# A change to a kernel

A Trainium2 kernel in raw Bass. Each change is traced through the code before it is run; then its result is given, and at the end why.

## The inputs

From the reference program:

~~~python
kernel_name = 'mk_metaformer_d2_conv_nhwc128_r2_41f5a6'
~~~

The reference program's inputs, by name, type and shape:

~~~text
x: float32 [1, 256, 256, 64]
L0_conv_mask: float32 [1, 256, 256]
L0_conv_ln_in_w: float32 [64]
L0_conv_ln_in_b: float32 [64]
L0_conv_w_ap: float32 [64, 64]
L0_conv_b_ap: float32 [64]
L0_conv_w_ag: float32 [64, 64]
L0_conv_b_ag: float32 [64]
L0_conv_w_bp: float32 [64, 64]
L0_conv_b_bp: float32 [64]
L0_conv_w_bg: float32 [64, 64]
L0_conv_b_bg: float32 [64]
L0_conv_ln_out_w: float32 [64]
L0_conv_ln_out_b: float32 [64]
L0_conv_w_z: float32 [64, 64]
L0_conv_b_z: float32 [64]
L0_conv_w_g: float32 [64, 64]
L0_conv_b_g: float32 [64]
L0_ffn_W: float32 [64, 64]
L0_ffn_V: float32 [64, 64]
L0_ffn_gamma: float32 [64]
L0_ffn_beta: float32 [64]
L1_conv_mask: float32 [1, 256, 256]
L1_conv_w_ap: float32 [64, 64]
L1_conv_b_ap: float32 [64]
L1_conv_w_ag: float32 [64, 64]
L1_conv_b_ag: float32 [64]
L1_conv_w_bp: float32 [64, 64]
L1_conv_b_bp: float32 [64]
L1_conv_w_bg: float32 [64, 64]
L1_conv_b_bg: float32 [64]
L1_conv_w_g: float32 [64, 64]
L1_conv_b_g: float32 [64]
L1_conv_w_z: float32 [64, 64]
L1_conv_b_z: float32 [64]
L1_conv_ln_in_w: float32 [64]
L1_conv_ln_in_b: float32 [64]
L1_conv_ln_out_w: float32 [64]
L1_conv_ln_out_b: float32 [64]
L1_ffn_router_w: float32 [64, 8]
L1_ffn_router_b: float32 [8]
L1_ffn_expert_w: float32 [8, 64, 64]
L1_ffn_expert_b: float32 [8, 64]
~~~

## The kernel

This version passes the check below. Parts that the changes do not touch are left out, as marked.

~~~python
from contextlib import ExitStack
import numpy as np
import concourse.bass as bass
from concourse import mybir
F32 = mybir.dt.float32
BF16 = mybir.dt.bfloat16
I32 = mybir.dt.int32
ALU = mybir.AluOpType
ACT = mybir.ActivationFunctionType
AX = mybir.AxisListType
P = 128
N = 256
C = 64
H = 2
R = 4
G = N // R
BLK = 32
NB = N // BLK
RB = NB // H
CH = 2
YROWS = 2 * R
YB = N // YROWS
E = 8
class Scope(ExitStack):
# ... lines 25 to 27 left out
    def sb(self, name, shape, dt=F32):
        return self.enter_context(self.nc.sbuf_tensor(f"{self.tag}_{name}", shape, dt))
    def ps(self, name, shape=(P, 512), dt=F32):
        return self.enter_context(self.nc.psum_tensor(f"{self.tag}_{name}", list(shape), dt))
    def sem(self, name):
        self.sems.append(self.nc.alloc_semaphore(f"{self.tag}_{name}"))
        return self.sems[-1]
# ... lines 35 to 39 left out
def over(ap, n):
    return ap.unsqueeze(len(ap.shape)).to_broadcast(list(ap.shape) + [n])
def constants(nc, ident, ones3, numbers):
    with Scope(nc, "cst") as m:
        made, rows_made = m.sem("made"), m.sem("rows_made")
        with nc.Block() as block:
            @block.vector
            def _(dve):
                dve.memset(ones3[:], 0.0).then_inc(rows_made, 1)
                dve.wait_ge(rows_made, 1)
                for q in range(3):
                    dve.memset(ones3[32 * q:32 * q + 1, :], 1.0).then_inc(rows_made, 1)
            @block.gpsimd
            def _(pool):
                pool.memset(ident[:], 0.0).then_inc(made, 1)
                pool.memset(numbers[:, 0:1], -0.5).then_inc(made, 1)
                pool.memset(numbers[:, 1:2], 1.0).then_inc(made, 1)
                pool.memset(numbers[:, 2:3], 1.5).then_inc(made, 1)
                pool.wait_ge(made, 4)
                pool.affine_select(out=ident[:], in_=ident[:], compare_op=ALU.not_equal, fill=1.0, base=0,
                                   pattern=[[-1, P]], channel_multiplier=1).then_inc(made, 1)
def center_weights(nc, tag, weights, ident, banks, biases=None):
    with Scope(nc, tag) as m:
        center = m.sb("center", [P, P])
        deal = m.sb("deal", [P, P]) if biases else None
        pc = banks
        step, centered = m.sem("step"), m.sem("centered")
        cuts = [(w, bias, at, min(at + 512, w.shape[1])) for w, bias in zip(weights, biases or weights)
                for at in range(0, w.shape[1], 512)]
        with nc.Block() as block:
            @block.vector
            def _(dve):
                if biases:
                    dve.memset(deal[:], 0.0)
                dve.memset(center[:], 0.0).then_inc(step, 1)
                dve.wait_ge(step, 1)
                for h in range(H):
                    if biases:
                        dve.memset(deal[32 * h:32 * h + 1, h * C:(h + 1) * C], 1.0 / C)
                    ins = dve.memset(center[h * C:(h + 1) * C, h * C:(h + 1) * C], -1.0 / C)
                ins.then_inc(step, 1)
                dve.wait_ge(step, 2)
                dve.tensor_tensor(center[:], center[:], ident[:], ALU.add).then_inc(step, 1)
                for n, (w, bias, a, b) in enumerate(cuts):
                    dve.wait_ge(centered, n + 1)
                    dve.tensor_copy(w[:, a:b], pc[n % 2][:, 0:b - a]).then_inc(step, 1)
            @block.tensor
            def _(pe):
                for n, (w, bias, a, b) in enumerate(cuts):
                    pe.wait_ge(step, 3 + max(n - 1, 0))
                    ins = pe.matmul(pc[n % 2][:, 0:b - a], center[:], w[:, a:b], start=True, stop=not biases)
# ... lines 91 to 167 stand in the diff
    scale, eps = kind
    stats = [m.sb(f"ln_stats{q}", [P, tiles // 2, 2, 3]) for q in range(2)]
    var = [m.sb(f"ln_var{q}", [P, tiles]) for q in range(2)]
    rstd = [m.sb(f"ln_rstd{q}", [P, tiles]) for q in range(2)]
    counted, var_made, known, scaled = (m.sem(n) for n in ("ln_counted", "ln_var_made", "ln_known", "ln_scaled"))
    def take_stats(dve, q, pairs, first):
        for k, pair in enumerate(pairs):
            ins = dve.bn_stats(stats[q][:, first + k].rearrange("p t s -> p (t s)"), pair.rearrange("p t c -> p c t"))
        if first + len(pairs) == tiles // 2:
            ins.then_inc(counted, 1)
    def finish_variances(dve, n, q):
        dve.wait_ge(counted, n + 1)
        dve.tensor_scalar(var[q][:].rearrange("p (k t) -> p k t", t=2), stats[q][:, :, :, 2], scale / C, eps,
                          ALU.mult, ALU.add).then_inc(var_made, 1)
    def find_variances(dve, n, q, pairs):
        take_stats(dve, q, pairs, 0)
        finish_variances(dve, n, q)
    def find_scales(pool, n, q):
        pool.wait_ge(var_made, n + 1)
        pool.tensor_tensor(rstd[q][:], var[q][:], numbers[:, 0:1].to_broadcast([P, tiles]), ALU.pow
                           ).then_inc(scaled if shifts else known, 1)
        if shifts:
            pool.wait_ge(scaled, n + 1)
            pool.tensor_tensor(shifts[q][:].rearrange("p (k t) -> p k t", t=2), stats[q][:, :, :, 1],
                               rstd[q][:].rearrange("p (k t) -> p k t", t=2), ALU.mult).then_inc(known, 1)
# ... lines 193 to 201 left out
        self.turn, self.base, self.looped, self.body = turn, base, looped, body
# ... lines 203 to 216 left out
def unit_steps(eng, step, first, last, head, tail, body=8):
# ... lines 218 to 225 left out
def fold_weights(nc, tag, packed, cols, weight, bank):
    with Scope(nc, tag) as m:
        pack = m.sb("pack", [P, P + 2 + cols])
        fold = m.sb("fold", [P, P])
        loaded, made, folded = m.sem("loaded"), m.sem("made"), m.sem("folded")
        with nc.Block() as block:
            @block.sync
            def _(sp):
                sp.dma_start(pack[:], packed).then_inc(loaded, 16)
            @block.vector
            def _(dve):
                dve.wait_ge(loaded, 16)
                dve.tensor_scalar(fold[:], pack[:, 0:P], pack[:, P:P + 1], pack[:, P + 1:P + 2], ALU.mult, ALU.add
                                  ).then_inc(made, 1)
                dve.wait_ge(folded, 1)
                dve.tensor_scalar(weight, bank[:, 0:cols], 1.0 / C, None, ALU.mult).then_inc(made, 1)
            @block.tensor
            def _(pe):
                pe.wait_ge(made, 1)
                pe.matmul(bank[:, 0:cols], fold[:], pack[:, P + 2:], start=True, stop=True).then_inc(folded, 1)
MAGIC = 0x5f3759df - (1 << 22) - (1 << 31)
def conv_project(nc, tag, x, mask, packed, a_res, b_dram, gate_dram, ident, numbers, parts=None):
    KINDS = 5
    COLS = KINDS * C
    HALF = P // 2
    CHUNKS = C // CH
    PIECES = 4
    PIECE = CHUNKS // PIECES
    PER = BLK // R
    B_STORED = 16 * H * PIECES
    T = H * R
    SCALE, EPS = DOUBLE
    with Scope(nc, tag) as m:
        weight = m.sb("weight", [P, COLS])
        tp = m.ps("tp")
# ... lines 261 to 268 left out
        stats = [m.sb(f"stats{q}", [P, 4, T, 3]) for q in range(2)]
        half_var = [m.sb(f"half_var{q}", [P, 4, T]) for q in range(2)]
        shifted = m.sb("shifted", [P, 4 * T], I32)
        guess = m.sb("guess", [P, 4 * T], I32)
        root = m.sb("root", [P, 4, T])
        rstd = [m.sb(f"rstd{q}", [P, 4, T]) for q in range(2)]
# ... lines 275 to 278 left out
        x_in = [m.sem(f"x_in{q}") for q in range(8)]
# ... lines 280 to 282 left out
        y_in, y_turned, summed = m.sem("y_in"), m.sem("y_turned"), m.sem("summed")
        counted, guessed, refined, scaled = (m.sem(n) for n in ("counted", "guessed", "refined", "scaled"))
        xn_act, xn_pool, xt_made, zt_made = (m.sem(n) for n in ("xn_act", "xn_pool", "xt_made", "zt_made"))
        v_made, sig_made, prod_made, masked, seen = (
            m.sem(n) for n in ("v_made", "sig_made", "prod_made", "masked", "seen"))
        REFINES = 14
        FIRST, LAST = -10, G + 4
# ... lines 290 to 294 left out
        def slot(u, i):
            return (u.n * R + i) % 3
        with nc.Block() as block:
# ... lines 298 to 478 left out
            def _(act):
                def normalise(u, part):
# ... lines 481 to 487 left out
                    for i in range(part * R // 2, (part + 1) * R // 2):
                        ins = act.activation(xn[u.mod(2)][:, i, 0, :], xs[u.mod(8)][:, 0, i, :], ACT.Identity,
                                             scale=rstd[q][:, k, i * H:i * H + 1], bias=lift[q][:, k, i * H:i * H + 1])
# ... lines 491 to 519 left out
            def _(pe):
                def turn_y(u):
# ... lines 522 to 525 left out
                    if (u - 1).real:
                        pe.wait_ge(summed, u.n)
# ... lines 528 to 530 left out
                def flip(u):
# ... lines 532 to 541 left out
                def project(u, i):
                    if not u.real:
                        return
                    if i == 0:
                        pe.wait_ge(zt_made, u.n + 1)
                        pe.sem_inc(seen, 1)
                    row = u.n * R + i
                    if row >= 3:
                        pe.wait_ge(prod_made, row - 2)
                        pe.sem_inc(seen, 1)
                    for h in range(H):
                        half = slice(h * HALF, (h + 1) * HALF)
                        pe.matmul(pv[slot(u, i)][:, h, 0:COLS], zt[u.mod(2)][half, i * P:(i + 1) * P], weight[half, :],
                                  start=True, stop=True).then_inc(v_made, 1)
                def step(s):
                    project(s, 0)
                    turn_y(s + 8)
                    project(s, 1)
                    flip(s + 1)
# ... lines 561 to 754 stand in the diff
        average = m.sb("average", [P, P])
        gamma_col, beta_col = m.sb("gamma", [P, 1]), m.sb("beta", [P, 1])
        xs = [m.sb(f"x{q}", [P, H, R, C]) for q in range(4)]
        xn = [m.sb(f"xn{q}", [P, R, H, C]) for q in range(2)]
        zt = [m.sb(f"zt{q}", [P, R * P]) for q in range(2)]
        find_variances, find_scales, rstd, known, (take_stats, finish_variances) = layer_norm(m, H * R, PLAIN, numbers)
        batch = m.sb("batch", [P, G, 6])
        moments = m.sb("moments", [P, 2])
        means, diff, var = m.sb("means", [P, 1]), m.sb("diff", [P, 1]), m.sb("var", [P, 1])
        inv = m.sb("inv", [P, 1])
        tp = [m.ps(f"tp{q}") for q in range(2)]
        po = [m.ps(f"po{q}") for q in range(2)]
        pm = m.ps("pm")
        pm2 = m.ps("pm2")
        x_in = [m.sem(f"x_in{q}") for q in range(4)]
        w_in, zeroed, w_made = m.sem("w_in"), m.sem("zeroed"), m.sem("w_made")
        xn_made, xt_made, zt_made, o_made, wx_made, counted = (
            m.sem(n) for n in ("xn_made", "xt_made", "zt_made", "o_made", "wx_made", "counted"))
        end = m.sem("end")
        inv_made = m.sem("inv_made")
        averaged = m.sem("averaged")
        with nc.Block() as block:
            @block.sync
            def _(sp):
                sp.wait_ge(zeroed, 1)
                for h in range(H):
                    sp.dma_start(weight[h * C:(h + 1) * C, h * C:(h + 1) * C], w_t).then_inc(w_in, 16)
                    sp.dma_start(gamma_col[h * C:(h + 1) * C, :], gamma.unsqueeze(1)).then_inc(w_in, 16)
                    sp.dma_start(beta_col[h * C:(h + 1) * C, :], beta.unsqueeze(1)).then_inc(w_in, 16)
                sp.wait_ge(w_in, 16 * 3 * H)
            @block.vector
            def _(dve):
                dve.memset(weight[:], 0.0).then_inc(zeroed, 1)
        center_weights(nc, tag + "c", [weight[:]], ident, po)
        with nc.Block() as block:
            @block.sync
            def _(sp):
                sp.sem_inc(xn_made, 4)
                with sp.Fori(0, G // 4) as t:
                    for j in range(4):
                        n = t * 4 + j
                        sp.wait_ge(xn_made, n + 1)
                        sp.dma_start(xs[j][:], x[:, :, bass.ds(n * R, R), :]).then_inc(x_in[j], 16)
            @block.vector
            def _(dve):
                at = 0
                for a in range(H):
                    for b in range(H):
                        cols = average[:, a * C:(a + 1) * C]
# ... lines 804 to 810 left out
                def measure(n, t, j):
                    dve.wait_ge(x_in[j], 16 * (t + 1))
                    take_stats(dve, j % 2, [xs[j][:, h, i:i + 2, :] for h in range(H) for i in range(0, R, 2)], 0)
# ... lines 814 to 818 left out
                def count(u):
# ... lines 820 to 855 left out
            def _(pool):
                find_scales(pool, 0, 0)
                find_scales(pool, 1, 1)
                find_scales(pool, 2, 0)
                def unit(u, t, j, ahead):
                    if ahead > 2:
                        find_scales(pool, u + 3, (j + 3) % 2)
                quads(pool, unit)
                pool.wait_ge(end, 2 * H + 6)
                pool.tensor_tensor(inv[:], inv[:], numbers[:, 0:1], ALU.pow).then_inc(inv_made, 1)
            @block.tensor
            def _(pe):
                def flip(n, q):
                    pe.wait_ge(xn_made, n + 5)
                    for i in range(R):
                        ins = pe.transpose(tp[q][:, i * P:(i + 1) * P], xn[q][:, i].rearrange("p h c -> p (h c)"),
                                           ident[:])
                    ins.then_inc(xt_made, 1)
# ... lines 874 to 902 left out
def scan(nc, tag, v_t, wx, scale, shift, y_dram):
    STEPS = 64
    SH = P // STEPS
    CHUNKS = N * H * SH
    WARM = 16
    NY = 8
# ... lines 909 to 921 left out
        pc = m.ps("count")
        v_in, zeroed, started, product, summed, y_made, ends_made, check, counted, again_made = (
            m.sem(n) for n in ("v_in", "zeroed", "started", "product", "summed", "y_made", "ends_made", "check",
                               "counted", "again_made"))
        seen = m.sem("seen")
        CHECKS = 5
        stored = [m.sem(f"stored{q}") for q in range(2)]
# ... lines 929 to 940 left out
        def sweeps(eng, run, sets_flag=False):
# ... lines 942 to 1063 left out
def experts(nc, tag, x, packed, selector, out, ident, numbers):
    T = H * R
    EP = E // 2
    F16 = mybir.dt.float16
    HALF = P // 2
    with Scope(nc, tag) as m:
        pack = m.sb("pack", list(packed.shape))
        cut = {}
        at = 0
        for name, width in EXPERT_PACK:
# ... lines 1074 to 1079 left out
        rest = [m.sb(f"rest{q}", [P, H, R, C]) for q in range(4)]
# ... lines 1081 to 1085 left out
        stats = [m.sb(f"stats{q}", [P, T, 3]) for q in range(2)]
        var = [m.sb(f"var{q}", [P, T]) for q in range(2)]
        rstd = [m.sb(f"rstd{q}", [P, T]) for q in range(2)]
# ... lines 1089 to 1091 left out
        below = m.sb("below", [P, T4, E])
        first = m.sb("first", [P, T4, E])
# ... lines 1094 to 1102 left out
        tp = m.ps("tp")
        rt = m.ps("routing")
        po = m.ps("po")
        tb = m.ps("tb")
        pb = [m.ps(f"spread{q}") for q in range(4)]
        loaded, folded, weights_made = (m.sem(n) for n in ("loaded", "folded", "weights_made"))
        with nc.Block() as block:
            @block.sync
            def _(sp):
                sp.dma_start(pack[:], packed).then_inc(loaded, 16)
                sp.dma_start(select[:].rearrange("p h e c -> p (h e c)"), selector).then_inc(loaded, 16)
            @block.tensor
            def _(pe):
                pe.wait_ge(loaded, 32)
                pe.matmul(pb[0][:, 0:EP * C], cut["center"], cut["expert"], start=True, stop=False)
                pe.matmul(pb[0][:, 0:EP * C], cut["deal"], cut["expert_bias"], start=False, stop=True)
                pe.matmul(pb[1][:, 0:H * E], cut["center"], cut["router"], start=True, stop=False)
                pe.matmul(pb[1][:, 0:H * E], cut["deal"], cut["router_bias"], start=False, stop=True
                          ).then_inc(folded, 1)
            @block.vector
            def _(dve):
                dve.wait_ge(folded, 1)
                dve.tensor_copy(expert[:].rearrange("p e c -> p (e c)"), pb[0][:, 0:EP * C]).then_inc(weights_made, 1)
                dve.tensor_copy(router[:], pb[1][:, 0:H * E]).then_inc(weights_made, 1)
        x_in = [m.sem(f"x_in{q}") for q in range(4)]
        rest_in = [m.sem(f"rest_in{q}") for q in range(4)]
        stored = [m.sem(f"stored{q}") for q in range(4)]
        doubled = [m.sem(f"doubled{q}") for q in range(8)]
        counted, var_made, scaled, multiplied, known, xn_made, xt_made, zt_made, l_made, l_copied = (
            m.sem(n) for n in ("counted", "var_made", "scaled", "multiplied", "known", "xn_made", "xt_made", "zt_made", "l_made", "l_copied"))
# ... lines 1133 to 1136 left out
        e_made, y_copied, y_turned, out_made, seen = (
            m.sem(n) for n in ("e_made", "y_copied", "y_turned", "out_made", "seen"))
        RANK_STEPS, WEIGH_STEPS = 8, 6
        DVE_BLOCKS = 8
        FIRST, LAST, HEAD, TAIL = -12, G + 1, 14, 16
# ... lines 1142 to 1147 left out
        with nc.Block() as block:
# ... lines 1149 to 1389 left out
                def store(u):
                    if not u.real:
                        return
                    act.wait_ge(out_made, u.n + 1)
                    act.dma_start(out[:, :, row_block(u), :], rest[u.mod(4)][:]).then_inc(stored[u.mod(4)], 16)
# ... lines 1395 to 1409 left out
            def _(pe):
# ... lines 1411 to 1441 left out
                def spread_out(u, p):
# ... lines 1443 to 1450 left out
                    rows = wt16[(u.base // 4) % 2][:, u.mod(4) * P:(u.mod(4) + 1) * P]
# ... lines 1452 to 1497 left out
EXPERT_PACK = [("center", P), ("deal", P), ("expert", E // 2 * C), ("router", H * E), ("expert_bias", E // 2 * C),
               ("router_bias", H * E), ("rank", E), ("lower", 1), ("far", 1)]
def pack_experts(router_w, router_b, expert_w, expert_b):
    eye = np.eye(H, dtype=np.float32)
    ones = np.ones((C, C), np.float32)
    part = {
# ... lines 1504 to 1518 left out
    packed = np.concatenate([part[name] for name, _ in EXPERT_PACK], 1)
    row = np.arange(P)
    pick_h, pick_e = row % 16 // E, row % E
    h, e, half = np.arange(H)[:, None, None], 2 * np.arange(E // 2)[None, :, None], (np.arange(P) // C)[None, None, :]
    selector = (pick_h[:, None, None, None] == h) & (pick_e[:, None, None, None] == e + half)
    return packed, selector.reshape(P, -1).astype(np.float16)
def pack_conv(w):
    names = ("ag", "bg", "g", "ap", "bp")
    packed = np.zeros((P, P + 2 + 5 * C), np.float32)
    packed[0:C, 0:P] = np.tile(C * np.eye(C, dtype=np.float32) - 1.0, (1, 2))
    packed[0:C, P] = w["ln_in_w"]
    packed[0:C, P + 1] = w["ln_in_b"]
    packed[C, P + 1] = 1.0
# ... lines 1532 to 1539 stand in the diff
    b_dram = scratch("b_scratch", [H, C // CH, P, H, RB, BLK, CH])
    gate_dram = scratch("gate_scratch", [P, H, N, C])
    t0 = scratch("after_conv0", [P, H, N, C])
    y_dram = scratch("scan_scratch", [P, YB, P, YROWS])
    t1 = scratch("after_scan", [P, H, N, C])
    t2 = scratch("after_conv1", [P, H, N, C])
    with ExitStack() as s:
        ident = s.enter_context(nc.sbuf_tensor("ident", [P, P], F32))
        ones3 = s.enter_context(nc.sbuf_tensor("ones3", [P, P], BF16))
# ... lines 1549 to 1559 stand in the diff
                    scan_input(nc, "si", t0, a["L0_ffn_W_t"], a["L0_ffn_gamma"], a["L0_ffn_beta"], wx, scale, shift,
                               ident, numbers)
                    scan(nc, "sc", a["L0_ffn_V_t"], wx, scale, shift, y_dram)
        experts(nc, "ex", t2, a["expert_pack"], a["expert_select"], out, ident, numbers)
def kernel(**inputs):
    import concourse.bacc as bacc
    from concourse.bass_utils import run_bass_kernel_spmd
    arrays = {}
    for name, value in inputs.items():
        v = np.asarray(value)
        if name == "x":
            v = v.reshape(N, H, P, C).transpose(2, 1, 0, 3)
        elif name.endswith("_mask"):
# ... lines 1573 to 1581 stand in the diff
    nc = bacc.Bacc("TRN2", target_bir_lowering=False, num_devices=1)
    aps = {k: nc.dram_tensor("in_" + k, v.shape, mybir.dt.from_np(v.dtype), kind="ExternalInput").ap()
           for k, v in arrays.items()}
    out = nc.dram_tensor("out_0", (P, H, N, C), F32, kind="ExternalOutput").ap()
    build(nc, aps, out)
    r = run_bass_kernel_spmd(nc, [{"in_" + k: v for k, v in arrays.items()}], core_ids=[0])
    return r.results[0]["out_0"].transpose(2, 1, 0, 3).reshape(1, N, N, C)
~~~

## The check

Each version is built for the chip and then run in the instruction-level simulator with its race detector on. The run must end, and the outputs must be finite and agree with the reference within bounds. A version can fail by a data race, a semaphore race, a deadlock, NaN or inf, wrong values, a read of memory that it has not written, or a refusal by the build. The simulator fills memory that was never written with NaN and refuses most reads of bytes that still belong to an earlier tile.

## Change 1, to the kernel above

~~~diff
--- before.py
+++ after.py
@@ -91,77 +91,6 @@
                     if biases:
                         ins = pe.matmul(pc[n % 2][:, 0:b - a], deal[:], bias[:, a:b], start=False, stop=True)
                     ins.then_inc(centered, 1)
-def prepare_weights(nc, tag, weight, bias3, blocks, gain, offset, ident):
-    width = len(blocks) * H * C
-    with Scope(nc, tag) as m:
-        gain_col = m.sb("gain_col", [P, 1])
-        offset_col = m.sb("offset_col", [P, 1])
-        offset_rows = m.sb("offset_rows", [P, P])
-        bias_rows = m.sb("bias_rows", [P, width])
-        part = [m.sb(f"part{q}", [P, width], BF16) for q in range(3 if bias3 is not None else 0)]
-        folded = [m.ps(f"folded{q}") for q in range(2)]
-        zeroed, loaded, rows, summed, step = (m.sem(n) for n in ("zeroed", "loaded", "rows", "summed", "step"))
-        n_loads = len(blocks) * (H + 1) + 2 * H
-        cuts = [(at, min(at + 512, width)) for at in range(0, width, 512)]
-        with nc.Block() as block:
-            @block.sync
-            def _(sp):
-                sp.wait_ge(zeroed, 3)
-                for k, (matrix, bias) in enumerate(blocks):
-                    for h in range(H):
-                        at = (k * H + h) * C
-                        sp.dma_start(weight[h * C:(h + 1) * C, at:at + C], matrix).then_inc(loaded, 16)
-                    at = k * H * C
-                    sp.dma_start(bias_rows[0:65:32, at:at + H * C].rearrange("q (h c) -> q h c", h=H),
-                                 bias.unsqueeze(0).unsqueeze(0).to_broadcast([3, H, C])).then_inc(loaded, 16)
-                for h in range(H):
-                    sp.dma_start(gain_col[h * C:(h + 1) * C, :], gain.unsqueeze(1)).then_inc(loaded, 16)
-                    sp.dma_start(offset_col[h * C:(h + 1) * C, :], offset.unsqueeze(1)).then_inc(loaded, 16)
-            @block.tensor
-            def _(pe):
-                pe.wait_ge(rows, 1)
-                for q, (a, b) in enumerate(cuts):
-                    pe.matmul(folded[q][:, 0:b - a], offset_rows[:], weight[:, a:b],
-                              start=True, stop=True).then_inc(summed, 1)
-            @block.vector
-            def _(dve):
-                dve.memset(weight[:], 0.0).then_inc(zeroed, 1)
-                dve.memset(bias_rows[:], 0.0).then_inc(zeroed, 1)
-                dve.memset(offset_rows[:], 0.0).then_inc(zeroed, 1)
-                if bias3 is not None:
-                    dve.memset(bias3[:], 0.0).then_inc(step, 1)
-                dve.wait_ge(loaded, 16 * n_loads)
-                dve.wait_ge(zeroed, 3)
-                for q in range(3):
-                    ins = dve.tensor_copy(offset_rows[:, 32 * q:32 * q + 1], offset_col[:])
-                ins.then_inc(rows, 1)
-                dve.wait_ge(summed, len(cuts))
-                for q, (a, b) in enumerate(cuts):
-                    ins = dve.tensor_tensor(bias_rows[:, a:b], bias_rows[:, a:b], folded[q][:, 0:b - a], ALU.add)
-                ins.then_inc(step, 1)
-                dve.tensor_scalar(weight[:], weight[:], gain_col[:], None, ALU.mult).then_inc(step, 1)
-                if bias3 is None:
-                    dve.wait_ge(step, 2)
-                    columns = bias_rows[:].rearrange("p (k h c) -> p k h c", h=H, c=C)
-                    for h in range(H):
-                        dve.memset(columns[32 * h:32 * h + 1, :, 1 - h, :], 0.0)
-                    return
-                at = 3
-                dve.wait_ge(step, at)
-                for q in range(3):
-                    dve.tensor_copy(part[q][:], bias_rows[:]).then_inc(step, 1)
-                    at += 1
-                    dve.wait_ge(step, at)
-                    if q < 2:
-                        dve.tensor_tensor(bias_rows[:], bias_rows[:], part[q][:], ALU.subtract).then_inc(step, 1)
-                        at += 1
-                        dve.wait_ge(step, at)
-                cols = bias3.shape[1]
-                for q in range(3):
-                    ins = dve.tensor_copy(bias3[32 * q:32 * q + 32, :], part[q][32 * q:32 * q + 32, 0:cols])
-                ins.then_inc(step, 1)
-        center_weights(nc, tag + "c", [weight[:]], ident, folded,
-                       [bias_rows[:]] if bias3 is None else None)
 PLAIN = (1.0, 1e-5)
 DOUBLE = (1.0 + 1e-5, 1e-11)
 def layer_norm(m, tiles, kind, numbers, shifts=None):
@@ -561,194 +490,284 @@
                     project(s, 2)
                     project(s, 3)
                 run(pe, step)
-def conv_combine(nc, tag, x, w, a_res, b_dram, gate_dram, out, ident, ones3, numbers):
-    TI = P
-    TILES = [(h, ih) for h in range(H) for ih in range(N // TI)]
-    STEPS = 16
-    SR = TI // STEPS
-    SC = C // STEPS
-    SUBS = SC // CH
-    BUFS = 3
-    TURN = 2 * BUFS
+def newton(pool, numbers, guess, half_var, root, rstd, done, base):
+    three_halves = numbers[:, 2:3].to_broadcast(list(rstd.shape))
+    for k in range(3):
+        was = guess if k == 0 else rstd
+        for j, (out, a, b, op) in enumerate([(root, was, was, ALU.mult), (root, root, half_var, ALU.mult),
+                                             (root, root, three_halves, ALU.subtract), (rstd, was, root, ALU.mult)]):
+            if j or k:
+                pool.wait_ge(done, base + 4 * k + j)
+            pool.tensor_tensor(out, a, b, op).then_inc(done, 1)
+def conv_combine(nc, tag, x, packed, a_res, b_dram, gate_dram, out, ident, ones3, numbers):
+    CHUNKS = C // CH
+    SR = 8
+    STEPS = N // SR
     PAIRS = SR // 2
-    ROUNDS = len(TILES) + 1
-    last_step = len(TILES) * STEPS - 1
+    QUAD = 4 * SR
+    LAST = H * STEPS
+    ROOTS = 12
+    LEAD = 6
+    SAFE = STEPS - 4
     rows = [t.rearrange("p h i c -> p (h i) c") for t in (x, gate_dram, out)]
     with Scope(nc, tag) as m:
         weight = m.sb("weight", [P, H * C])
         bias3 = m.sb("bias3", [P, C], BF16)
-        prepare_weights(nc, tag + "p", weight, bias3, [(w["w_z"], w["b_z"])], w["ln_out_w"], w["ln_out_b"], ident)
-        ptile = [m.sb(f"p{q}", [P, TI, C]) for q in range(2)]
-        bch = [m.sb(f"bch{q}", [P, H, P, CH]) for q in range(BUFS)]
-        gs = [m.sb(f"g{q}", [P, SR, C]) for q in range(2)]
-        pn = m.sb("pn", [P, SR, C])
-        pt = m.sb("pt", [P, PAIRS * P])
-        find_variances, find_scales, rstd, known, _ = layer_norm(m, SR, PLAIN, numbers)
-        psum = [m.ps(f"sum{q}") for q in range(2)]
+        po = [m.ps(f"po{q}") for q in range(2)]
+        fold_projection(nc, tag + "w", packed, weight, bias3, po)
+        ptile = m.sb("p", [P, N, C])
+        room = [m.sb(f"room{q}", [P, 512]) for q in range(6)]
+        stats = m.sb("stats", [P, 4, SR, 3])
+        half_var = m.sb("half_var", [P, QUAD])
+        shifted = m.sb("shifted", [P, QUAD], I32)
+        guess = m.sb("guess", [P, QUAD], I32)
+        root = m.sb("root", [P, QUAD])
+        rstd = [m.sb(f"rstd{q}", [P, 4, SR]) for q in range(2)]
+        psum = [m.ps(f"sum{q}") for q in range(3)]
         tp = [m.ps(f"tp{q}") for q in range(2)]
-        po = [m.ps(f"po{q}") for q in range(2)]
-        b_in = [m.sem(f"b_in{j}") for j in range(BUFS)]
+        gs = room[4:6]
+        b_in = [m.sem(f"b_in{q}") for q in range(6)]
+        x_in = [m.sem(f"x_in{q}") for q in range(4)]
+        g_in = [m.sem(f"g_in{q}") for q in range(2)]
         chunk_used, p_made = m.sem("chunk_used"), m.sem("p_made")
-        x_in = [m.sem(f"x_in{q}") for q in range(2)]
-        g_in = [m.sem(f"g_in{q}") for q in range(2)]
-        pn_made, pt_made, pt_copied, o_made, gated, added, stored = (
-            m.sem(n) for n in ("pn_made", "pt_made", "pt_copied", "o_made", "gated", "added", "stored"))
-        def rounds(eng, body):
-            for r in range(ROUNDS):
-                for q in range(2):
-                    body(r, 0, q, q == 0, False, (0, (r * STEPS + q) * SUBS))
-                with eng.Fori(0, (STEPS - 4) // TURN) as turn:
-                    for k in range(TURN):
-                        body(r, turn * BUFS + (1 + k // 2), k % 2, False, False, (turn, (r * STEPS + 2 + k) * SUBS))
-                for q in range(2):
-                    body(r, STEPS // 2 - 1, q, False, q == 1, (0, ((r + 1) * STEPS - 2 + q) * SUBS))
-        def chunk(at, j):
-            turn, number = at
-            return (number + j) % BUFS, turn * (TURN * SUBS // BUFS) + (number + j) // BUFS
-        def now(part, r, t, q):
-            if r > 0:
-                half = t + (r - 1) * (STEPS // 2)
-                part(half * 2 + q, half, q, r - 1)
-        def behind(part, r, t, q, first):
-            if r > 0 and not (r == 1 and first):
-                half = t + (r - 1) * (STEPS // 2) - (1 - q)
-                part(half * 2 + 1 - q, half, 1 - q, r - 2 if first else r - 1)
-        def before(part, r, t, q, last):
-            if r == 1 and isinstance(t, int) and t == 0 and q == 0:
-                part(0, 0, 0, 0)
-            if r > 0 and not (r == ROUNDS - 1 and last):
-                half = t + (r - 1) * (STEPS // 2) + q
-                part(half * 2 + 1 - q, half, 1 - q, r if last else r - 1)
-        def at_end(part):
-            part(last_step, last_step // 2, 1, len(TILES) - 1)
-        def slot(n, tile, i=None):
-            at = (n - tile * STEPS) * SR
-            return bass.ds(at, SR) if i is None else bass.ds(at + i, 2)
+        counted, guessed, refined = m.sem("counted"), m.sem("guessed"), m.sem("refined")
+        pn_made, flipped, pt_copied, o_made, gated, added = (
+            m.sem(n) for n in ("pn_made", "flipped", "pt_copied", "o_made", "gated", "added"))
+        stored_early, stored_late, stored, seen = (
+            m.sem(n) for n in ("stored_early", "stored_late", "stored", "seen"))
+        def buffer(k):
+            if k < CHUNKS:
+                return k % 6, k // 6, k - 6
+            t = k - CHUNKS
+            q = t % 2
+            first_half = len(range(q, CHUNKS, 6))
+            return q, first_half + t // 2, k - 2 if t >= 2 else max(range(q, CHUNKS, 6))
+        def pn(n):
+            return room[2 if n < STEPS or n % 2 == 0 else 0][:].rearrange("p (i c) -> p i c", c=C)
+        def pt(n):
+            return room[3 if n < STEPS or n % 2 == 0 else 1]
+        def spare(n):
+            return 1 if n <= STEPS else 2
+        def p_rows(n, i, count):
+            at = n % STEPS * SR + i
+            if n < STEPS:
+                return ptile[:, at:at + count, :]
+            return a_res[:, 0, :, at:at + count].rearrange("p c i -> p i c")
+        def x_rows(n):
+            return ptile[:, n % STEPS * SR:(n % STEPS + 1) * SR, :]
         with nc.Block() as block:
             @block.sync
             def _(sp):
-                sp.sem_inc(chunk_used, BUFS)
-                def body(r, t, q, first, last, at):
-                    if r < len(TILES):
-                        for j in range(SUBS):
-                            s = t * 2 + q
-                            buf, _ = chunk(at, j)
-                            sp.wait_ge(chunk_used, (s + r * STEPS) * SUBS + j + 1)
-                            sp.dma_start(bch[buf][:].rearrange("p k j c -> p (k j c)"),
-                                         b_dram[TILES[r][0], bass.ds(s * SUBS + j, 1)]
-                                         .rearrange("n p k b j c -> p (n k b j c)")).then_inc(b_in[buf], 16)
-                rounds(sp, body)
+                def load_b(k):
+                    q, _, last = buffer(k)
+                    if last >= 0:
+                        sp.wait_ge(chunk_used, last + 1)
+                    sp.dma_start(room[q][:], b_dram[k // CHUNKS, k % CHUNKS].rearrange("p k b j c -> p (k b j c)")
+                                 ).then_inc(b_in[q], 16)
+                def load_x(n):
+                    if n < STEPS:
+                        sp.wait_ge(pn_made, n + 1)
+                    elif n % STEPS < SAFE:
+                        sp.wait_ge(stored_early, 16 * SAFE)
+                    else:
+                        sp.wait_ge(stored_late, 16 * (STEPS - SAFE))
+                    if n >= 4:
+                        sp.sem_inc(seen, 1)
+                        sp.wait_ge(added, n - 3)
+                        sp.sem_inc(seen, 1)
+                    sp.dma_start(x_rows(n), rows[0][:, n * SR:(n + 1) * SR, :]).then_inc(x_in[n % 4], 16)
+                for k in range(CHUNKS + 2):
+                    load_b(k)
+                for n in range(STEPS):
+                    load_x(n)
+                    if n + 2 < CHUNKS:
+                        load_b(CHUNKS + n + 2)
+                for n in range(STEPS, LAST):
+                    load_x(n)
             @block.tensor
             def _(pe):
-                pe.sem_inc(pt_made, 1)
-                def add_up(r, s, q, chunks):
-                    _, ih = TILES[r]
-                    n = s + r * STEPS
-                    pe.wait_ge(p_made, n + 1)
-                    for j in range(SUBS):
-                        buf, before_it = chunk(chunks, j)
-                        pe.wait_ge(b_in[buf], (before_it + 1) * 16)
-                        for c in range(CH):
-                            at = (j * CH + c) * TI
-                            for k in range(H):
-                                ins = pe.matmul(psum[q][:, at:at + TI], bch[buf][:, k, :, c],
-                                                a_res[:, k, bass.ds(s * SC + j * CH + c, 1), ih * TI:(ih + 1) * TI],
-                                                start=k == 0, stop=k == H - 1)
-                        ins.then_inc(chunk_used, 1)
-                def flip(n, half, q, tile):
+                def add_up(k):
+                    q, before_it, _ = buffer(k)
+                    b = room[q][:].rearrange("p (k j c) -> p k j c", k=H, c=CH)
+                    pe.wait_ge(b_in[q], (before_it + 1) * 16)
+                    if k >= 3:
+                        pe.wait_ge(p_made, k - 2)
+                    for c in range(CH):
+                        for half in range(H):
+                            ins = pe.matmul(psum[k % 3][:, c * N:(c + 1) * N], b[:, half, :, c],
+                                            a_res[:, half, k % CHUNKS * CH + c, :], start=half == 0, stop=half == H - 1)
+                    ins.then_inc(chunk_used, 1)
+                def flip(n):
                     pe.wait_ge(pn_made, n + 1)
+                    if n >= 2:
+                        pe.wait_ge(pt_copied, n - 1)
                     for j in range(PAIRS):
-                        ins = pe.transpose(tp[q][:, j * P:(j + 1) * P],
-                                           pn[:, 2 * j:2 * j + 2, :].rearrange("p i c -> p (i c)"), ident[:])
-                    ins.then_inc(pt_made, 1)
-                def project(n, half, q, tile):
+                        ins = pe.transpose(tp[n % 2][:, j * P:(j + 1) * P],
+                                           pn(n)[:, 2 * j:2 * j + 2, :].rearrange("p i c -> p (i c)"), ident[:])
+                    ins.then_inc(flipped, 1)
+                def project(n):
                     pe.wait_ge(pt_copied, n + 1)
-                    pe.wait_ge(gated, n + 1)
-                    pe.matmul(po[q][:], ones3[:], bias3[:].unsqueeze(1).to_broadcast([P, SR, C]),
+                    if n >= 2:
+                        pe.wait_ge(gated, n - 1)
+                    pe.matmul(po[n % 2][:], ones3[:], bias3[:].unsqueeze(1).to_broadcast([P, SR, C]),
                               start=True, stop=True)
                     for j in range(PAIRS):
-                        ins = pe.matmul(po[q][:, j * 2 * C:(j + 1) * 2 * C], pt[:, j * P:(j + 1) * P], weight[:],
+                        ins = pe.matmul(po[n % 2][:, j * 2 * C:(j + 1) * 2 * C], pt(n)[:, j * P:(j + 1) * P], weight[:],
                                         start=False, stop=True, skip_group_check=True)
                     ins.then_inc(o_made, 1)
-                def body(r, t, q, first, last, at):
-                    if r < len(TILES):
-                        add_up(r, t * 2 + q, q, at)
-                    behind(project, r, t, q, first)
-                    now(flip, r, t, q)
-                rounds(pe, body)
-                at_end(project)
+                for k in range(CHUNKS):
+                    add_up(k)
+                for n in range(STEPS):
+                    add_up(CHUNKS + n)
+                    if n:
+                        project(n - 1)
+                    flip(n)
+                project(STEPS - 1)
+                for n in range(STEPS, LAST):
+                    flip(n)
+                    if n > STEPS:
+                        project(n - 1)
+                project(LAST - 1)
             @block.vector
             def _(dve):
-                dve.sem_inc(gated, 2)
-                def measure(n, half, q, tile):
-                    dve.wait_ge(p_made, (tile + 1) * STEPS + 2)
-                    find_variances(dve, n, q, [ptile[tile % 2][:, slot(n, tile, i), :] for i in range(0, SR, 2)])
-                def scale(n, half, q, tile):
-                    dve.wait_ge(known, n + 1)
-                    dve.wait_ge(pt_made, n + 1)
-                    dve.tensor_tensor(pn[:], ptile[tile % 2][:, slot(n, tile), :], over(rstd[q][:], C),
-                                      ALU.mult).then_inc(pn_made, 1)
-                def gate(n, half, q, tile):
+                def measure(n):
+                    dve.wait_ge(p_made, CHUNKS if n < STEPS else 2 * CHUNKS)
+                    if n % 4 == 0 and n:
+                        dve.wait_ge(guessed, n // 4 * 3 - 2)
+                    for i in range(0, SR, 2):
+                        ins = dve.bn_stats(stats[:, n % 4, i:i + 2, :].rearrange("p t s -> p (t s)"),
+                                           p_rows(n, i, 2).rearrange("p t c -> p c t"))
+                    ins.then_inc(counted, 1)
+                    if n % 4 == 3:
+                        first_guess(n // 4)
+                def first_guess(quad):
+                    dve.wait_ge(counted, quad * 4 + 4)
+                    if quad:
+                        dve.wait_ge(refined, quad * ROOTS)
+                    dve.tensor_scalar(half_var[:], stats[:, :, :, 2].rearrange("p n i -> p (n i)"), 0.5 / C, 0.5e-5,
+                                      ALU.mult, ALU.add).then_inc(guessed, 1)
+                    dve.wait_ge(guessed, quad * 3 + 1)
+                    dve.tensor_scalar(shifted[:], half_var[:].bitcast(I32), 1, None, ALU.logical_shift_right
+                                      ).then_inc(guessed, 1)
+                    dve.wait_ge(guessed, quad * 3 + 2)
+                    dve.tensor_scalar(guess[:], shifted[:], -1, MAGIC, ALU.mult, ALU.add).then_inc(guessed, 1)
+                def scale(n):
+                    dve.wait_ge(refined, (n // 4 + 1) * ROOTS)
+                    if n:
+                        dve.wait_ge(flipped, n + 1 - spare(n))
+                    else:
+                        dve.wait_ge(chunk_used, CHUNKS)
+                    dve.tensor_tensor(pn(n), p_rows(n, 0, SR), over(rstd[n // 4 % 2][:, n % 4, :], C), ALU.mult
+                                      ).then_inc(pn_made, 1)
+                def gate(n):
                     dve.wait_ge(o_made, n + 1)
-                    dve.wait_ge(g_in[q], (half + 1) * 16)
-                    flat = gs[q][:].rearrange("p i c -> p (i c)")
-                    dve.tensor_tensor(flat, po[q][:], flat, ALU.mult).then_inc(gated, 1)
-                def body(r, t, q, first, last, at):
-                    before(measure, r, t, q, last)
-                    now(scale, r, t, q)
-                    behind(gate, r, t, q, first)
-                rounds(dve, body)
-                at_end(gate)
+                    dve.wait_ge(g_in[n % 2], (n // 2 + 1) * 16)
+                    dve.tensor_tensor(gs[n % 2][:], po[n % 2][:], gs[n % 2][:], ALU.mult).then_inc(gated, 1)
+                for half in range(H):
+                    for n in range(half * STEPS, half * STEPS + LEAD):
+                        measure(n)
+                    for n in range(half * STEPS, (half + 1) * STEPS):
+                        scale(n)
+                        if n + LEAD < (half + 1) * STEPS:
+                            measure(n + LEAD)
+                        if n % STEPS:
+                            gate(n - 1)
+                    gate(n)
             @block.gpsimd
             def _(pool):
-                def rescaling(n, half, q, tile):
-                    find_scales(pool, n, q)
-                def add(n, half, q, tile):
-                    pool.wait_ge(gated, n + 3)
-                    pool.wait_ge(x_in[q], (half + 1) * 16)
-                    at = ptile[tile % 2][:, slot(n, tile), :]
-                    pool.tensor_tensor(at, at, gs[q][:], ALU.add).then_inc(added, 1)
-                def body(r, t, q, first, last, at):
-                    before(rescaling, r, t, q, last)
-                    behind(add, r, t, q, first)
-                rounds(pool, body)
-                at_end(add)
+                def refine(quad):
+                    pool.wait_ge(guessed, quad * 3 + 3)
+                    if quad >= 2:
+                        pool.wait_ge(pn_made, (quad - 1) * 4)
+                    newton(pool, numbers, guess[:].bitcast(F32), half_var[:], root[:],
+                           rstd[quad % 2][:].rearrange("p n i -> p (n i)"), refined, quad * ROOTS)
+                def add(n):
+                    pool.wait_ge(gated, n + 1)
+                    pool.wait_ge(x_in[n % 4], (n // 4 + 1) * 16)
+                    pool.tensor_tensor(x_rows(n), x_rows(n), gs[n % 2][:].rearrange("p (i c) -> p i c", c=C), ALU.add
+                                       ).then_inc(added, 1)
+                for half in range(H):
+                    refine(half * STEPS // 4)
+                    for n in range(half * STEPS, (half + 1) * STEPS):
+                        if n % 4 == 2 and n + 4 < (half + 1) * STEPS:
+                            refine(n // 4 + 1)
+                        if n % STEPS:
+                            add(n - 1)
+                    add(n)
             @block.scalar
             def _(act):
-                act.sem_inc(p_made, 2)
-                def fetch_gate(n, q):
-                    act.dma_start(gs[q][:], rows[1][:, bass.ds(n * SR, SR), :]).then_inc(g_in[q], 16)
-                fetch_gate(0, 0)
-                fetch_gate(1, 1)
-                def take_sums(r, s, q):
-                    n = s + r * STEPS
-                    act.wait_ge(chunk_used, (n + 1) * SUBS + BUFS)
-                    act.activation(ptile[r % 2][:, :, bass.ds(s * SC, SC)].rearrange("p i c -> p c i"),
-                                   psum[q][:].rearrange("p (c i) -> p c i", c=SC), ACT.Copy).then_inc(p_made, 1)
-                def take_flipped(n, half, q, tile):
-                    act.wait_ge(pt_made, n + 2)
-                    act.activation(pt[:], tp[q][:], ACT.Copy).then_inc(pt_copied, 1)
-                    act.dma_start(ptile[tile % 2][:, slot(n, tile), :],
-                                  rows[0][:, bass.ds(n * SR, SR), :]).then_inc(x_in[q], 16)
-                def store(n, half, q, tile):
+                def take_sums(k):
+                    act.wait_ge(chunk_used, k + 1)
+                    c0 = k % CHUNKS * CH
+                    to = ptile[:, :, c0:c0 + CH].rearrange("p i c -> p c i") if k < CHUNKS else a_res[:, 0, c0:c0 + CH, :]
+                    act.activation(to, psum[k % 3][:].rearrange("p (c i) -> p c i", c=CH), ACT.Copy).then_inc(p_made, 1)
+                def fetch_gate(n):
+                    if n >= LAST:
+                        return
+                    act.dma_start(gs[n % 2][:].rearrange("p (i c) -> p i c", c=C), rows[1][:, n * SR:(n + 1) * SR, :]
+                                  ).then_inc(g_in[n % 2], 16)
+                def take_flipped(n):
+                    act.wait_ge(flipped, n + 1)
+                    if n:
+                        act.wait_ge(o_made, n + 1 - spare(n))
+                    act.activation(pt(n)[:], tp[n % 2][:], ACT.Copy).then_inc(pt_copied, 1)
+                def store(n):
                     act.wait_ge(added, n + 1)
-                    act.dma_start(rows[2][:, bass.ds(n * SR, SR), :],
-                                  ptile[tile % 2][:, slot(n, tile), :]).then_inc(stored, 16)
-                    if not isinstance(n, int) or n + 2 <= last_step:
-                        fetch_gate(n + 2, q)
-                def body(r, t, q, first, last, at):
-                    if first:
-                        behind(store, r, t, q, first)
-                        if 2 <= r < len(TILES):
-                            act.wait_ge(stored, 16 * STEPS * (r - 1))
-                    if r < len(TILES):
-                        take_sums(r, t * 2 + q, q)
-                    now(take_flipped, r, t, q)
-                    if not first:
-                        behind(store, r, t, q, first)
-                rounds(act, body)
-                at_end(store)
-                act.wait_ge(stored, 16 * (last_step + 1))
+                    act.dma_start(rows[2][:, n * SR:(n + 1) * SR, :], x_rows(n)).then_inc(
+                        stored_early if n < SAFE else stored_late if n < STEPS else stored, 16)
+                    fetch_gate(n + 2)
+                for k in range(CHUNKS):
+                    take_sums(k)
+                fetch_gate(0)
+                fetch_gate(1)
+                for n in range(STEPS):
+                    take_sums(CHUNKS + n)
+                    take_flipped(n)
+                    if n:
+                        store(n - 1)
+                for n in range(STEPS, LAST):
+                    store(n - 1) if n == STEPS else None
+                    take_flipped(n)
+                    if n > STEPS:
+                        store(n - 1)
+                store(LAST - 1)
+                act.wait_ge(stored, 16 * STEPS)
+def fold_projection(nc, tag, packed, weight, bias3, banks):
+    with Scope(nc, tag) as m:
+        pack = m.sb("pack", [P, 2 * P + 2 + C])
+        fold = m.sb("fold", [P, P])
+        offset = m.sb("offset", [P, P])
+        rest = [m.sb(f"rest{q}", [P, C]) for q in range(2)]
+        part = [m.sb(f"part{q}", [P, C], BF16) for q in range(3)]
+        loaded, made, folded = m.sem("loaded"), m.sem("made"), m.sem("folded")
+        center, matrix, below = pack[:, 0:P], pack[:, P:2 * P], pack[:, 2 * P + 2:]
+        with nc.Block() as block:
+            @block.sync
+            def _(sp):
+                sp.dma_start(pack[:], packed).then_inc(loaded, 16)
+            @block.tensor
+            def _(pe):
+                pe.wait_ge(made, 2)
+                pe.matmul(banks[0][:, 0:P], fold[:], matrix, start=True, stop=True).then_inc(folded, 1)
+                pe.matmul(banks[1][:, 0:C], offset[:], below, start=True, stop=True).then_inc(folded, 1)
+            @block.vector
+            def _(dve):
+                dve.wait_ge(loaded, 16)
+                dve.tensor_scalar(fold[:], center, pack[:, 2 * P:2 * P + 1], None, ALU.mult).then_inc(made, 1)
+                dve.tensor_copy(offset[:], pack[:, 2 * P + 1:2 * P + 2].to_broadcast([P, P])).then_inc(made, 1)
+                dve.wait_ge(folded, 2)
+                dve.tensor_scalar(weight[:], banks[0][:, 0:P], 1.0 / C, None, ALU.mult).then_inc(made, 1)
+                was = banks[1][:, 0:C]
+                for q in range(3):
+                    dve.tensor_copy(part[q][:], was).then_inc(made, 1)
+                    dve.wait_ge(made, 4 + 2 * q)
+                    if q < 2:
+                        dve.tensor_tensor(rest[q][:], was, part[q][:], ALU.subtract).then_inc(made, 1)
+                        dve.wait_ge(made, 5 + 2 * q)
+                        was = rest[q][:]
+                for q in range(3):
+                    ins = dve.tensor_copy(bias3[32 * q:32 * q + 32, :], part[q][32 * q:32 * q + 32, :])
+                ins.then_inc(made, 1)
 def scan_input(nc, tag, x, w_t, gamma, beta, wx, scale, shift, ident, numbers):
     with Scope(nc, tag) as m:
         weight = m.sb("weight", [P, P])
@@ -1532,8 +1551,19 @@
     packed[0:C, P + 2:] = np.concatenate([w["w_" + k] for k in names], 1)
     packed[C, P + 2:] = np.concatenate([w["b_" + k] for k in names])
     return packed
+def pack_projection(w):
+    packed = np.zeros((P, 2 * P + 2 + C), np.float32)
+    packed[:, 0:P] = np.kron(np.eye(2, dtype=np.float32), C * np.eye(C, dtype=np.float32) - 1.0)
+    packed[0:C, P:P + C] = w["w_z"]
+    packed[C:P, P + C:2 * P] = w["w_z"]
+    packed[:, 2 * P] = np.tile(w["ln_out_w"], 2)
+    packed[0:C, 2 * P + 1] = w["ln_out_b"]
+    packed[C, 2 * P + 1] = 1.0
+    packed[0:C, 2 * P + 2:] = w["w_z"]
+    packed[C, 2 * P + 2:] = w["b_z"]
+    return packed
 CONV_IN = ["ln_in_w", "ln_in_b", "w_ap", "b_ap", "w_ag", "b_ag", "w_bp", "b_bp", "w_bg", "b_bg", "w_g", "b_g"]
-CONV = ["ln_out_w", "ln_out_b", "w_z", "b_z"]
+CONV_OUT = ["ln_out_w", "ln_out_b", "w_z", "b_z"]
 def build(nc, a, out):
     def scratch(name, shape):
         return nc.dram_tensor(name, shape, F32, kind="Internal").ap()
@@ -1549,11 +1579,10 @@
         numbers = s.enter_context(nc.sbuf_tensor("numbers", [P, 3], F32))
         constants(nc, ident, ones3, numbers)
         for layer, (x, y, parts) in enumerate([(a["x"], t0, None), (t1, t2, (t0, y_dram))]):
-            w = {k: a[f"L{layer}_conv_{k}"] for k in CONV}
             with nc.sbuf_tensor(f"a_res{layer}", [P, H, C, N], F32) as a_res:
                 conv_project(nc, f"cp{layer}", x, a[f"L{layer}_conv_mask"], a[f"L{layer}_conv_pack"], a_res, b_dram, gate_dram, ident,
                              numbers, parts)
-                conv_combine(nc, f"cc{layer}", x, w, a_res, b_dram, gate_dram, y, ident, ones3, numbers)
+                conv_combine(nc, f"cc{layer}", x, a[f"L{layer}_conv_pack_out"], a_res, b_dram, gate_dram, y, ident, ones3, numbers)
             if layer == 0:
                 with nc.sbuf_tensor("wx", [P, P, N], F32) as wx, nc.sbuf_tensor("bn_scale", [P, 1], F32) as scale, \
                         nc.sbuf_tensor("bn_shift", [P, 1], F32) as shift:
@@ -1573,9 +1602,10 @@
             v = v.reshape(N, H, P).transpose(2, 1, 0)
         elif name in ("L0_ffn_W", "L0_ffn_V"):
             name, v = name + "_t", v.T
-        if not name.startswith("L1_ffn") and name[8:] not in CONV_IN:
+        if not name.startswith("L1_ffn") and name[8:] not in CONV_IN + CONV_OUT:
             arrays[name] = np.ascontiguousarray(v)
     for layer in ("L0_conv_", "L1_conv_"):
+        arrays[layer + "pack_out"] = pack_projection({k: np.asarray(inputs[layer + k]) for k in CONV_OUT})
         arrays[layer + "pack"] = pack_conv({k: np.asarray(inputs[layer + k]) for k in CONV_IN})
     arrays["expert_pack"], arrays["expert_select"] = pack_experts(
         *(np.asarray(inputs["L1_ffn_" + k]) for k in ("router_w", "router_b", "expert_w", "expert_b")))
~~~

### Trace

1. The hunks in order.
   - `prepare_weights` is deleted, including its `memset` of `weight`, `bias_rows`, `offset_rows` and `bias3`.
   - `newton` is added: 12 Pool instructions per call on `guess`, `half_var`, `root` and `rstd`.
   - `conv_combine` is rewritten. It has one `ptile` [P,256,64], six `room` buffers of 2 KiB, PSUM `po` x2, `psum` x3 and `tp` x2, and new semaphores. Half 1 of the sums goes into `a_res[:, 0]`.
   - `fold_projection` is added and writes `weight` and `bias3`.
   - `pack_projection`, `CONV_OUT` and the `_pack_out` argument are added on the host side.

2. Callers of the deleted function: the printed uses are inside `conv_combine` only, and `scan_input` calls `center_weights`, which stays. `name[8:]` strips "L0_conv_", and `arrays[layer + "pack_out"]` gives `L0_conv_pack_out`, the name that `build` reads. The packed width 2P+2+C matches `pack`.

3. Space, in bytes per partition.
   - `a_res` 131072, `ptile` 65536, `room` 12288: 208896.
   - `weight` 512, `bias3` 128, `stats` 384, `half_var`, `shifted`, `guess` and `root` 512 together, `rstd` 256: 1792.
   - `ident` 512, `ones3` 256, `numbers` 12, padded to perhaps 32: 800.
   - Total 211488, against about 208 KiB usable (224 KiB less 16 KiB of scratch, by the Trainium skill's SBUF page). It fits. PSUM uses 7 of 8 banks.

4. Chunk buffers. For k<32, q=k%6 and the load waits `chunk_used >= k-5`. For k=32, q=0 and `first_half`=6 (0,6,..,30), last=30, so the wait is 31. For k=33 the wait is 32, and for k=34 it is 33. `b_in[0]` for k=32 is awaited at 7*16, the seventh load of room 0. The counts agree.

5. Room reuse. `scale(0)` writes room 2 after `chunk_used >= 32`. `fetch_gate(0)` follows `take_sums(31)`, which waited for 32. In half 1, `scale(33)` writes room 0 after `flipped >= 32`. Flip 31 stands behind `add_up(63)` on PE, and matmuls complete in order. `take_flipped(33)` writes room 1 after `o_made >= 32`, also behind chunk 63. `scale(34)` waits `flipped >= 33`, the reader of room 2 at n=32. No overwrite is found.

6. PSUM sums. `add_up(k)` waits `p_made >= k-2`, so `take_sums(k-3)` has drained that bank. Within a bank, the c=0 group ends before the c=1 group's start clears bits, so nothing is lost. `take_sums(32+n)` writes `a_res[:, 0, 2n:2n+2]` after chunk 32+n was consumed, the last reader of those channels.

7. Could the four engines and SP wait on each other? For middle trip n=10:
   - PE `add_up(42)` needs chunk 42, loaded after `load_x(8)`, which needs `pn_made` 9 and `added` 5.
   - `project(9)` needs `pt_copied` 10, issued by ACT before `take_sums(42)`.
   - DVE `gate(9)` follows `scale(10)`, which needs `flipped` 10.
   - ACT `store(9)` needs `added` 10, which needs `gated` 10 and `load_x(9)`. That load stands behind `load_b(42)`, needing `chunk_used` 41.
   
   All point backwards. At the turn, `load_x(32)` waits `stored_early` 448, the 28 stores with n<28, and slots 28 to 31 wait the four late ones. No cycle appears.

8. The root. Each `measure` at a new quad waits `guessed >= 3*quad-2`, so `half_var` has consumed `stats`. `first_guess(1)` waits `refined` 12. The Pool reaches `refine(1)` at n=2, with measure 7 already done at DVE trip n=1. `scale(4)` needs 24. `rstd[quad%2]` is rewritten after `pn_made >= 4*(quad-1)`. The seed is negative (MAGIC less 2^31), and three steps each computing y*(r-1.5) flip the sign three times, giving a positive root. 2^22 accounts for the halved variance.

9. The fold: `fold` = center times the gain per row, so `fold.T @ matrix` divided by C is the centred, gained projection, block diagonal over the two rows of a pair. `made` counts fold 1, offset 2, weight 3, part 0 at 4, rest 0 at 5, part 1 at 6, rest 1 at 7 and part 2 at 8. The waits 4, 5, 6, 7, 8 match.

10. Who writes `bias3`, a [P, C] BF16 tensor? In `fold_projection` the only writer is

    `for q in range(3): ... bias3[32 * q:32 * q + 32, :]`

    With q=0,1,2 that covers partitions 0-31, 32-63 and 64-95. Partitions 96-127 get nothing. The deleted function had `dve.memset(bias3[:], 0.0)`, and no printed line replaces it.

11. Who reads it? `project(n)` runs

    `pe.matmul(po[n % 2][:], ones3[:], bias3[:].unsqueeze(1).to_broadcast([P, SR, C]), start=True, stop=True)`.

    Both operands span all 128 partitions, so the contraction includes rows 96-127. `ones3` there is 0 (1.0 only at rows 0, 32, 64). Does the zero hide the rows? A matmul multiplies each row and sums, as the Trainium skill's TensorE page describes (`lhsT.T @ rhs`). 0 times NaN or Inf is NaN, so zero weights do not mask such a row.

12. What do those bytes hold? If never written, they are the simulator's NaN fill. If the allocation reuses the space of `conv_project`'s `weight` (also the first tensor of its scope, 1280 bytes, covering offsets 512-640), they are fp32 words read as bf16 pairs. A low half has exponent 0xFF about once in 256, and 32 rows times 32 words give 1024 low halves, so about four NaN or Inf are expected. Either way a NaN in one row of a column reaches every output partition of that column in `po`.

13. It spreads: `gate(0)` multiplies `po` into `gs`, `add(0)` puts it in `x_rows(0)`, and `store(0)` writes it to `out`, for layer 0 already.

14. Weighing: steps 2 to 9 show no fault in ordering, space or counts. The unwritten rows 96-127 of `bias3` are read on every schedule at the first `project(0)`. The forecast is NaN in the projection. A refused read of unwritten memory is the nearest alternative, and finite stale bytes are the small chance of a pass.

Verdict before the run: it produces NaN or inf (chance of passing: 6 in 100).

### Result

The version read memory that it had not written, or went out of bounds.

~~~text
RuntimeError: Attempt to read data for sbuf tensor cc0_bias3 (id: 41) accessed memory that's potentially conflicting with
  - cp0_weight (line 29, 
~~~

## Trying a fix

Steps 10 to 12 found this fault. The refused read of `cc0_bias3` concerns its unwritten partitions 96 to 127, whose bytes still belong to `cp0_weight`, the overlap step 12 considered. The message is cut after "line 29". The repair tried here writes zeros there.

~~~diff
--- before.py
+++ after.py
@@ -754,4 +754,5 @@
             def _(dve):
                 dve.wait_ge(loaded, 16)
+                dve.memset(bias3[96:P, :], 0.0)
                 dve.tensor_scalar(fold[:], center, pack[:, 2 * P:2 * P + 1], None, ALU.mult).then_inc(made, 1)
                 dve.tensor_copy(offset[:], pack[:, 2 * P + 1:2 * P + 2].to_broadcast([P, P])).then_inc(made, 1)
~~~

The memset fills partitions 96 to 127 and the three copies fill 0 to 95, so `project` reads only written rows. The ranges are disjoint, so no wait is needed between them, and the later `made` increments of the same engine come after the memset with their counts unchanged. No space is added. The remaining risk is a second fault in the rewritten `conv_combine`, which the early stop would have hidden; the counts traced there agree, so a pass is likely. Chance of passing: 85 in 100.

The patched version passed the check.

The pass confirms that the unwritten rows of `bias3` were the fault and that no second one stopped the check; the patched version was not run on a chip. The patch cures the fault: it writes the missing partitions with one instruction, adds no wait, and gives up no part of the change. The printed hunks of the change show no other place with this slip. The run proves no hunk alone.

## Why change 1 failed

The rule is the check's own: most reads of bytes that still belong to an earlier tile are refused, this matmul operand's among them, whatever values they hold and whatever they are multiplied by. Before the change, `dve.memset(bias3[:], 0.0)` in `prepare_weights` wrote every partition before the three block copies.

On a chip, finite stale values times 0 add nothing, while a stale NaN or Inf pattern would likely spoil a whole column. Which bits lie there is not printed and was not run, so harm is unclear.

The trace in hindsight. The forecast missed the form of the failure: it expected NaN in the projection, and the run stopped at a refused read. Step 10 decided the case, with step 11 naming the likely reader.

Step 12 is false in "Either way a NaN in one row": its own second case, reuse of `cp0_weight`, is the one that occurred, and that read is refused before any product. Step 13 therefore was not reached, and step 14's "The forecast is NaN in the projection" ranked the two wrongly. Step 14 is also false in "finite stale bytes are the small chance of a pass": the refusal does not depend on the values.

The estimate of about four bad patterns rests on an assumption about the low bits. The recounts that hold include 211488 bytes in step 3, the wait of 31 for chunk 32 in step 4, 448 for the early stores in step 7 and `made` 8 in step 9. The patched version's pass fits them.

To carry over. When a setup routine is replaced, list each `memset` it did and check that the new writes cover every byte that a later instruction reads, rows that a matmul multiplies by zero included. In the simulator, most reads of bytes left by an earlier tensor are refused at the read, as here, before any NaN can form.
